# A change to a kernel

A Trainium2 kernel in raw Bass. Each change is traced through the code before it is run; then its result is given, and at the end why.

## The inputs

The reference program's inputs, by name, type and shape:

~~~text
x: float32 [8, 256, 128]
condB_deltat: float32 [8]
itok_B_0_15: int32 [8]
L0_cond_amplitudes: float32 [64]
L0_cond_frequencies: float32 [64]
L0_attn_ln_w: float32 [2, 128]
L0_attn_ln_b: float32 [2, 128]
L0_attn_Wk: float32 [2, 128, 128]
L0_attn_Wv: float32 [2, 128, 128]
L0_attn_Wr: float32 [2, 128, 128]
L0_attn_Wo: float32 [2, 128, 128]
L0_cond2_weight: float32 [16, 128, 128]
L0_cond2_bias: float32 [16, 128]
L0_ffn_wg: float32 [128, 8]
L0_ffn_w1: float32 [8, 128, 512]
L0_ffn_b1: float32 [8, 512]
L0_ffn_w2: float32 [8, 512, 128]
L0_ffn_b2: float32 [8, 128]
~~~

## The kernel

This version passes the check below. Parts that the changes do not touch are left out, as marked.

~~~python
from contextlib import ExitStack
import concourse.bass as bass
from concourse import mybir
ALU = mybir.AluOpType
ACT = mybir.ActivationFunctionType
AX_X = mybir.AxisListType.X
F32 = mybir.dt.float32
BF16 = mybir.dt.bfloat16
F32R = mybir.dt.float32r
I32 = mybir.dt.int32
B, S, D = 8, 256, 128
J = 4
Q = 4
BT = B * S // Q
NL = 2
E, DFF = 8, 512
FC = DFF // D
NCAT = 16
NTOK = B * S
# ... lines 20 to 23 left out
GC = -(-CAP // 128)
# ... lines 25 to 27 left out
LAST_ORDER = [0, 1, 3, 2, 4]
ROW = 2 * D + 2
GATE, TOK = 2 * D, 2 * D + 1
# ... lines 31 to 39 stand in the diff
NT = Q * J
R_DT, R_AMP, R_FREQ = 0, NT, 2 * NT
NROT = 3 * NT
TWO_PI = 6.283185307179586
C1 = 6.28125
# ... lines 45 to 51 stand in the diff
            return ctx.enter_context(nc.sbuf_tensor(name, shape, dt))
        def sem(name):
            return ctx.enter_context(nc.semaphore(name))
        slots = nc.dram_tensor("slots", (SLOTS, ROW), F32).ap()
        room = sb("room", [128, 4 * Q * BT])
# ... lines 57 to 68 stand in the diff
        b2row = sb("b2row", [128, D])
        identf = sb("identf", [128, 128])
        before = sb("before", [128, 128], BF16)
        onesb = sb("onesb", [128, 128], BF16)
        none = sb("none", [128, 128], BF16)
        decay = sb("decay", [128, BT])
# ... lines 75 to 78 left out
        ranki = sb("ranki", [128, J, E], I32)
        rowi = sb("rowi", [128, 1], I32)
        pairi = sb("pairi", [128, 1], I32)
        sign = sb("sign", [128, 1])
        ang = sb("ang", [128, NT])
        turns = sb("turns", [128, 2, NT])
        red = sb("red", [128, 4, NT])
        sins = sb("sins", [128, 2, NT])
        cosr = sb("cosr", [128, 2, NT])
        amp = sb("amp", [128, NT])
        ac = sb("ac", [128, NT])
        asn = sb("asn", [128, NT])
        stats = sb("stats", [128, NSTEP, J, 6])
        mv = sb("mv", [128, NSTEP, J, 2])
        veps = sb("veps", [128, NSTEP, J])
        rstd = sb("rstd", [128, NSTEP, J])
        nmean = sb("nmean", [128, NSTEP, J])
        shift = sb("shift", [128, NSTEP, J])
        nrm = sb("nrm", [128, 2, J, D])
        xn = sb("xn", [128, 2, BT])
        vs = sb("vs", [128, 2, BT])
        th = sb("th", [128, 2, BT])
        kv = sb("kv", [128, 2, BT])
# ... lines 102 to 108 stand in the diff
        lexp = sb("lexp", [128, Q, J, E])
        lsum = sb("lsum", [128, Q, J])
# ... lines 111 to 113 left out
        base = sb("base", [128, Q, J])
# ... lines 115 to 118 left out
        slot = sb("slot", [128, Q, J], I32)
# ... lines 120 to 126 left out
        fin_end = ot_end + PAIRS * PC * D
        hid = room[:, 0:hid_end].rearrange("p (i f c) -> p i f c", i=2, f=FC)
# ... lines 129 to 139 stand in the diff
        wt_in = [sem(f"wt_in{l}") for l in range(NL)]
        wcat_in = [sem(f"wcat_in{b}") for b in range(B)]
        w1_in = [sem(f"w1_in{i}") for i in range(PAIRS)]
        w2_in = [sem(f"w2_in{i}") for i in range(PAIRS)]
        slots_empty = sem("slots_empty")
        zeroed, ident_ok, tri_ok, consts_ok, iotas_ok = (sem("zeroed"), sem("ident_ok"), sem("tri_ok"),
# ... lines 146 to 151 stand in the diff
        sx_ok, h_ok = sem("sx_ok"), sem("h_ok")
        nmean_ok, shift_ok, nrm_a, nrm_p = sem("nmean_ok"), sem("shift_ok"), sem("nrm_a"), sem("nrm_p")
        stat_step, mv_ok, veps_ok, rstd_ok, tp_ok, xn_ok = (
            sem("stat_step"), sem("mv_ok"), sem("veps_ok"), sem("rstd_ok"), sem("tp_ok"), sem("xn_ok"))
# ... lines 156 to 170 stand in the diff
        rest_got = [sem(f"rest_got{i}") for i in range(PAIRS)]
        w1h_ok, w1l_ok = sem("w1h_ok"), sem("w1l_ok")
        g_tp, gh_ok, gl_ok, hid_mm, hid_a, hid_v, out_mm, ot_ok, o_tp, fin_ok, out_done = (
            sem("g_tp"), sem("gh_ok"), sem("gl_ok"), sem("hid_mm"), sem("hid_a"), sem("hid_v"), sem("out_mm"),
            sem("ot_ok"), sem("o_tp"), sem("fin_ok"), sem("out_done"))
        x_q = x.rearrange("(q p) (j d) -> q p j d", q=Q, j=J)
        xs_q = xs.rearrange("(q p) (j d) -> q p j d", q=Q, j=J)
        out_q = out.rearrange("(q p j) d -> q p j d", q=Q, j=J)
        slots_p = slots.rearrange("(i c p) w -> i p c w", c=PC, p=128)
        gather_cols = [slice(0, GC * 128), slice(GC * 128, 2 * CAP)]
        def hid_parts(e):
            return [FC * e + fc for fc in range(FC)]
        block = ctx.enter_context(nc.Block())
# ... lines 184 to 203 stand in the diff
                             ).then_inc(slots_empty, 16)
            for i in range(PAIRS):
                sp.dma_start(w1_sb[:, 2 * i:2 * i + 2, :], w1[:, 2 * i:2 * i + 2, :]).then_inc(w1_in[i], 16)
                sp.dma_start(w2_sb[:, 2 * i:2 * i + 2, :, :], w2[:, 2 * i:2 * i + 2, :, :]).then_inc(w2_in[i], 16)
            sp.dma_start(b2row[:, :], b2_last.to_broadcast([128, D])).then_inc(b2_in, 16)
# ... lines 209 to 215 stand in the diff
                    sp.dma_start(got[:, i, GC:PC, 0:D], slots_p[i][:, GC:PC, 0:D]).then_inc(in_got[i], 16)
                else:
                    sp.dma_start(got[:, i, :, 0:D], slots_p[i][:, :, 0:D]).then_inc(in_got[i], 16)
                sp.dma_start(got[:, i, :, D:ROW], slots_p[i][:, :, D:ROW]).then_inc(rest_got[i], 16)
        @block.gpsimd
        def _(pool):
            pool.memset(onesb[:, :], 1.0).then_inc(consts_ok, 1)
            pool.memset(warm[:, :], 1.0).then_inc(consts_ok, 1)
# ... lines 224 to 231 stand in the diff
                               pattern=[[-1, 128]], channel_multiplier=1).then_inc(ident_ok, 1)
            pool.wait_ge(empty_ok, 1)
            pool.iota(empty[:, TOK:TOK + 1].bitcast(I32), pattern=[[0, 1]], base=NOBODY, channel_multiplier=0
# ... lines 235 to 238 left out
            def power(n):
# ... lines 240 to 242 left out
                pool.tensor_tensor(rstd[:, n, :], veps[:, n, :], mhalf[:, :], ALU.pow).then_inc(rstd_ok, 1)
                pool.wait_ge(rstd_ok, n + 1)
                pool.wait_ge(nmean_ok, n + 1)
                pool.tensor_tensor(shift[:, n, :], nmean[:, n, :], rstd[:, n, :], ALU.mult).then_inc(shift_ok, 1)
            def normalize(n):
# ... lines 248 to 250 left out
                for j in range(NORM_A, J):
                    last = pool.tensor_scalar(nrm[:, n % 2, j, :], h[:, n % Q, j, :], rstd[:, n, j:j + 1],
                                              shift[:, n, j:j + 1], ALU.mult, ALU.add)
                last.then_inc(nrm_p, 1)
            def add_x(q):
                pool.wait_ge(res_ok, q + 1)
                pool.tensor_tensor(xh[:, q, :, :], h[:, q, :, :], xt[:, q, :, :], ALU.add).then_inc(xh_ok, 1)
            power(0)
            normalize(0)
            pool.iota(ranki[:, :, :], pattern=[[0, J], [-1, E]], base=E, channel_multiplier=0).then_inc(iotas_ok, 1)
            for q in range(Q):
                pool.iota(rows[:, q, :, TOK].bitcast(I32), pattern=[[1, J]], base=BT * q, channel_multiplier=J
# ... lines 263 to 265 left out
            pool.memset(before[:, :], 1.0).then_inc(zeroed, 1)
            pool.memset(none[:, :], 0.0).then_inc(tri_ok, 1)
# ... lines 268 to 273 stand in the diff
            normalize(3)
            for n in range(Q, NSTEP):
# ... lines 276 to 278 left out
            def scatter(q):
                pool.wait_ge(slot_ok, q + 1)
                pool.wait_ge(gate_ok, q + 1)
                pool.wait_ge(yrow_ok, q + 1)
                if q == 0:
                    pool.wait_ge(slots_empty, 16 * PAIRS)
                    pool.wait_ge(iotas_ok, 2 + Q)
# ... lines 286 to 292 stand in the diff
            for i in range(PAIRS):
                for n, c in enumerate(LAST_ORDER if i == PAIRS - 1 else range(PC)):
                    pool.wait_ge(fin_ok, PC * i + n + 1)
                    pool.indirect_dma_start(
                        out, bass.IndirectOffsetOnAxis(ap=got[:, i, c, TOK:TOK + 1].bitcast(I32), axis=0),
                        fin[:, i, c, :], None, bounds_check=NTOK - 1, oob_is_err=False).then_inc(out_done, 16)
            pool.wait_ge(out_done, 16 * PAIRS * PC)
# ... lines 300 to 313 stand in the diff
                if n >= 2:
                    act.wait_ge(tp_ok, n - 1)
                for j in range(NORM_A):
                    last = act.activation(nrm[:, n % 2, j, :], h[:, n % Q, j, :], ACT.Identity,
                                          bias=shift[:, n, j:j + 1], scale=rstd[:, n, j:j + 1])
                last.then_inc(nrm_a, 1)
            def evac_xn(n):
# ... lines 321 to 327 left out
                act.activation(xn[:, n % 2, :], psT[:, :], ACT.Identity,
                               bias=par[:, P_LNB + l:P_LNB + l + 1], scale=par[:, P_LNW + l:P_LNW + l + 1]
                               ).then_inc(xn_ok, 1)
            def evac_v(n):
# ... lines 332 to 334 left out
                act.activation(vs[:, n % 2, :], psV[:, :], ACT.Copy, scale=0.5 * (1.0 - DECAY)).then_inc(vs_ok, 1)
            def evac_r(n):
# ... lines 337 to 339 left out
                act.activation(th[:, n % 2, :], psR[:, :], ACT.Tanh, scale=0.5).then_inc(th_ok, 1)
            def post_x1t(q):
                act.wait_ge(x1_tp, q + 1)
# ... lines 343 to 398 stand in the diff
                if e % 2 == 0:
                    act.wait_ge(w1_in[e // 2], 16)
                act.activation(w1h[:, e, :], w1_sb[:, e, :], ACT.Copy).then_inc(w1h_ok, 1)
            def gather_t(i):
                if i >= 2:
                    act.wait_ge(hid_mm, 2 * FC * (i - 1))
                for part, cols in enumerate(gather_cols):
                    act.wait_ge(g_tp, 2 * i + part + 1)
                    act.activation(gh[:, i % 2, cols], bank[part][:, 0:cols.stop - cols.start], ACT.Copy
                                   ).then_inc(gh_ok, 1)
            def relu(e, parts=None):
                for n in parts or hid_parts(e)[0::2]:
# ... lines 411 to 413 left out
                    act.activation(hid[:, e % 2, n % FC, :], bank[2 + n % 3][:, 0:CAP], ACT.Relu,
                                   bias=par[:, P_B1 + n:P_B1 + n + 1]).then_inc(hid_a, 1)
            def out_t(e):
# ... lines 417 to 420 left out
                act.activation(ot[:, (e // 2) % 2, (e % 2) * CAP:(e % 2) * CAP + w], bank[5][:, 0:w], ACT.Identity,
                               bias=par[:, P_B2 + e:P_B2 + e + 1]).then_inc(ot_ok, 1)
# ... lines 423 to 436 left out
        def _(pe):
            def transposes(n):
# ... lines 439 to 442 left out
                else:
                    pe.wait_ge(xn_ok, n)
                for j in range(J):
                    last = pe.transpose(psT[:, j * 128:(j + 1) * 128], nrm[:, n % 2, j, :], identf[:, :])
                last.then_inc(tp_ok, 1)
            def project_v(n):
                l = n // Q
                if n % Q == 0:
                    pe.wait_ge(wt_in[l], 16)
                pe.wait_ge(xn_ok, n + 1)
                if n >= 1:
                    pe.wait_ge(vs_ok, n)
                pe.matmul(psV[:, :], wt[:, l, 1, :], xn[:, n % 2, :], start=True, stop=True).then_inc(v_mm, 1)
            def project_r(n):
                l = n // Q
                if n >= 1:
                    pe.wait_ge(th_ok, n)
                pe.matmul(psR[:, :], wt[:, l, 2, :], xn[:, n % 2, :], start=True, stop=True).then_inc(r_mm, 1)
            def project_k(n):
                l = n // Q
                if n >= 1:
                    pe.wait_ge(kv_ok, n)
                pe.matmul(psK[:, :], wt[:, l, 0, :], xn[:, n % 2, :], start=True, stop=True).then_inc(k_mm, 1)
            def mix_out(n):
# ... lines 467 to 469 left out
                    pe.wait_ge(res_ok, n)
                for j in range(J):
# ... lines 472 to 519 stand in the diff
                              start=(n == 0), stop=False)
                pe.wait_ge(hot_ok, q + 1)
                if q == 0:
                    pe.matmul(before_ps[:, :, :], before[:, :], hot[:, q, :, :], start=True, stop=False)
                for j in range(J - 1):
                    pe.matmul(before_ps[:, j + 1:J, :], onesb[:, :],
                              hot[:, q, j, :].unsqueeze(1).to_broadcast([128, J - 1 - j, E]),
                              start=False, stop=False, skip_group_check=True)
                last = pe.matmul(before_ps[:, :, :], none[:, :] if q == 0 else before[:, :], hot[:, q, :, :],
                                 start=False, stop=True)
                last.then_inc(before_ok, 1)
# ... lines 531 to 540 stand in the diff
            for n in range(NSTEP - 3):
                transposes(n + 2)
                mix_out(n)
# ... lines 544 to 576 stand in the diff
                    pe.wait_ge(first_got, 16)
                else:
                    pe.wait_ge(in_got[i], 16)
                    pe.wait_ge(gl_ok, 2 * i)
                for c in range(PC):
                    if i == 0 and c == GC:
                        pe.wait_ge(in_got[i], 16)
                    last = pe.transpose(bank[c // GC][:, (c % GC) * 128:(c % GC + 1) * 128], got[:, i, c, 0:D],
                                        identf[:, :])
                    if c in (GC - 1, PC - 1):
                        last.then_inc(g_tp, 1)
            def hidden(e, parts=None):
# ... lines 589 to 592 left out
                for n in parts or hid_parts(e):
                    if n >= 3:
                        pe.wait_ge(hid_v if (n - 3) % 2 else hid_a, (n - 3) // 2 + 1)
                    rows_f = slice((n % FC) * 128, (n % FC + 1) * 128)
# ... lines 597 to 602 left out
            def outer(e, width=CAP):
# ... lines 604 to 607 left out
                for n in hid_parts(e):
                    pe.wait_ge(hid_v if n % 2 else hid_a, n // 2 + 1)
                    last = pe.matmul(bank[5][:, 0:width], w2_sb[:, e, n % FC, :], hid[:, e % 2, n % FC, 0:width],
                                     start=(n % FC == 0), stop=(n % FC == FC - 1))
                last.then_inc(out_mm, 1)
            def direct(c):
                first = c * 128 - CAP
                for n in hid_parts(E - 1):
                    pe.wait_ge(hid_v if n % 2 else hid_a, n // 2 + 1)
                    last = pe.matmul(bank[c - 3][:, 0:D], hid[:, (E - 1) % 2, n % FC, first:first + 128],
                                     w2_sb[:, E - 1, n % FC, :], start=(n % FC == 0), stop=(n % FC == FC - 1))
                last.then_inc(direct_mm, 1)
            def back(e):
# ... lines 621 to 624 left out
                for n, c in enumerate(CHUNKS[e % 2][:1] if e == E - 1 else CHUNKS[e % 2]):
                    last = pe.transpose(bank[6 + e % 2][:, n * 128:(n + 1) * 128],
# ... lines 627 to 632 stand in the diff
                hidden(e + 1)
                if e:
# ... lines 635 to 649 left out
        def _(dve):
            steps = {}
            def link(ins, s):
                steps[s.name] = steps.get(s.name, 0) + 1
                ins.then_inc(s, 1)
                dve.wait_ge(s, steps[s.name])
            dve.memset(empty[:, :], 0.0).then_inc(empty_ok, 1)
            dve.wait_ge(iotas_ok, 1)
            link(dve.tensor_scalar(pairi[:, :], rowi[:, :], 2, None, ALU.bitwise_and), sign_step)
            dve.tensor_scalar(sign[:, :], pairi[:, :], -1.0, None, ALU.add)
            dve.wait_ge(rot_in, 16)
            link(dve.tensor_tensor(ang[:, :], rot[:, R_DT:R_DT + NT], rot[:, R_FREQ:R_FREQ + NT], ALU.mult), ang_step)
            link(dve.tensor_scalar(turns[:, 0, :], ang[:, :], 1.0 / TWO_PI, ROUND, ALU.mult, ALU.add), ang_step)
            link(dve.tensor_scalar(turns[:, 1, :], turns[:, 0, :], -ROUND, None, ALU.add), ang_step)
            link(dve.scalar_tensor_tensor(red[:, 0, :], turns[:, 1, :], -C1, ang[:, :], ALU.mult, ALU.add), ang_step)
            link(dve.scalar_tensor_tensor(red[:, 1, :], turns[:, 1, :], -C2, red[:, 0, :], ALU.mult, ALU.add),
                 ang_step)
# ... lines 667 to 678 stand in the diff
                dve.wait_ge(sx_ok, J * q + j + 1)
                dve.scalar_tensor_tensor(h[:, q, j, :], xt[:, q, j, :], ac[:, J * q + j:J * q + j + 1],
                                         sx[:, q, j, :], ALU.mult, ALU.add).then_inc(h_ok, 1)
            def tile_stats(n, j):
                dve.bn_stats(stats[:, n, j, :], h[:, n % Q, j, :]).then_inc(stat_step, 1)
            def gather_stats(n):
# ... lines 685 to 688 left out
                dve.tensor_scalar(veps[:, n, :], mv[:, n, :, 1], EPS, None, ALU.add).then_inc(veps_ok, 1)
                dve.tensor_scalar(nmean[:, n, :], mv[:, n, :, 0], -1.0, None, ALU.mult).then_inc(nmean_ok, 1)
            def rotate_stats(q):
                rotate(q, 0)
                for j in range(1, J):
                    rotate(q, j)
                    dve.wait_ge(h_ok, J * q + j)
                    tile_stats(q, j - 1)
                dve.wait_ge(h_ok, J * q + J)
                tile_stats(q, J - 1)
                gather_stats(q)
# ... lines 700 to 704 left out
            def times(n):
                dve.wait_ge(k_mm, n + 1)
                dve.wait_ge(vs_ok, n + 1)
                dve.tensor_tensor(kv[:, n % 2, :], psK[:, :], vs[:, n % 2, :], ALU.mult).then_inc(kv_ok, 1)
            def scan(n):
# ... lines 710 to 712 left out
                dve.tensor_tensor_scan(st[:, n % 2, :], decay[:, :], kv[:, n % 2, :], 0.0, ALU.mult, ALU.add
                                       ).then_inc(st_ok, 1)
            def gate_y(n):
# ... lines 716 to 719 left out
                dve.scalar_tensor_tensor(y[:, n % 2, :], th[:, n % 2, :], 1.0, st[:, n % 2, :], ALU.add, ALU.mult
                                         ).then_inc(y_ok, 1)
            def residual(n):
                q = n % Q
                dve.wait_ge(wo_ok, n + 1)
                ps = psO[:, :].rearrange("p (j d) -> p j d", j=J)
                if n < Q:
                    dve.wait_ge(nrm_a, n + 1)
                    dve.wait_ge(nrm_p, n + 1)
                    dve.tensor_tensor(h[:, q, :, :], ps, h[:, q, :, :], ALU.add).then_inc(res_ok, 1)
                else:
# ... lines 731 to 741 stand in the diff
                if q == 0:
                    dve.wait_ge(rank_ok, 1)
                dve.scalar_tensor_tensor(key[:, q, :, :], ldif[:, q, :, :], 0.0, rank[:, :, :],
                                         ALU.is_ge, ALU.mult).then_inc(key_ok, 1)
            def gate_first(q):
                dve.wait_ge(key_ok, q + 1)
                dve.tensor_reduce(kmax[:, q, :], key[:, q, :, :], AX_X, ALU.max).then_inc(kmax_ok, 1)
            def gate_hot(q):
                dve.wait_ge(kmax_ok, q + 1)
                dve.tensor_tensor(hot[:, q, :, :], key[:, q, :, :],
                                  kmax[:, q, :].unsqueeze(2).to_broadcast([128, J, E]), ALU.is_equal
                                  ).then_inc(hot_ok, 1)
                dve.tensor_scalar(base[:, q, :], kmax[:, q, :], -float(CAP), float(SLOTS), ALU.mult, ALU.add
                                  ).then_inc(base_ok, 1)
            def gate_sum(q):
                dve.wait_ge(lexp_ok, q + 1)
                dve.tensor_reduce(lsum[:, q, :], lexp[:, q, :, :], AX_X, ALU.add).then_inc(lsum_ok, 1)
            def gate_value(q):
                dve.wait_ge(lsum_ok, q + 1)
                dve.reciprocal(rows[:, q, :, GATE], lsum[:, q, :]).then_inc(gate_ok, 1)
            def place_sel(q):
                dve.wait_ge(before_ok, q + 1)
                dve.wait_ge(hot_ok, q + 1)
                dve.tensor_tensor(sel[:, q, :, :], before_ps, hot[:, q, :, :], ALU.mult).then_inc(sel_ok, 1)
            def place_pos(q):
                dve.wait_ge(sel_ok, q + 1)
                dve.tensor_reduce(pos[:, q, :], sel[:, q, :, :], AX_X, ALU.add).then_inc(pos_ok, 1)
            def place_slot(q):
                dve.wait_ge(pos_ok, q + 1)
                dve.wait_ge(base_ok, q + 1)
                dve.tensor_scalar(over[:, q, :], pos[:, q, :], float(CAP), float(SKIP), ALU.is_ge, ALU.mult
                                  ).then_inc(over_ok, 1)
                dve.tensor_tensor(place_in[:, q, :], pos[:, q, :], base[:, q, :], ALU.add).then_inc(place_ok, 1)
                dve.wait_ge(over_ok, q + 1)
                dve.wait_ge(place_ok, q + 1)
                dve.tensor_tensor(slot[:, q, :], over[:, q, :], place_in[:, q, :], ALU.add).then_inc(slot_ok, 1)
# ... lines 778 to 783 left out
            def place(q):
                place_sel(q)
                gate_sum(q)
# ... lines 787 to 794 stand in the diff
            rotate_stats(Q - 1)
            dve.wait_ge(iotas_ok, 2)
            dve.tensor_copy(rank[:, :, :], ranki[:, :, :]).then_inc(rank_ok, 1)
            for n in range(1, NSTEP):
                times(n)
                scan(n)
                residual(n - 1)
# ... lines 802 to 807 stand in the diff
            residual(7)
            gate_choice(1)
# ... lines 810 to 817 left out
            def gather_t(i):
                if i >= 2:
                    dve.wait_ge(hid_mm, 2 * FC * (i - 1))
                for part, cols in enumerate(gather_cols):
                    dve.wait_ge(gh_ok, 2 * i + part + 1)
                    dve.tensor_tensor(gl[:, i % 2, cols], bank[part][:, 0:cols.stop - cols.start], gh[:, i % 2, cols],
                                      ALU.subtract).then_inc(gl_ok, 1)
            def relu(e, parts=None):
                for n in parts or hid_parts(e)[1::2]:
# ... lines 827 to 829 left out
                    dve.tensor_scalar(hid[:, e % 2, n % FC, :], bank[2 + n % 3][:, 0:CAP],
                                      par[:, P_B1 + n:P_B1 + n + 1], 0.0, ALU.add, ALU.max).then_inc(hid_v, 1)
# ... lines 832 to 856 left out
            for c in (3, 4):
                dve.scalar_tensor_tensor(res_b2[:, c - 3, :], b2row[:, :], got[:, PAIRS - 1, c, GATE:GATE + 1],
                                         got[:, PAIRS - 1, c, D:2 * D], ALU.mult, ALU.add).then_inc(res_b2_ok, 1)
# ... lines 860 to 866 left out
def kernel(**inputs):
    import numpy as np
    import concourse.bacc as bacc
    from concourse.bass_utils import run_bass_kernel_spmd
    a = {k: np.asarray(v) for k, v in inputs.items()}
    def cols(v):
        return v.reshape(-1, D).T
    def tiles(v):
        return v.reshape(Q, J, 128, D).transpose(0, 2, 1, 3).reshape(Q * 128, BT)
    halves = np.arange(128)[:, None] // 4 + np.tile(np.arange(2) * 32, B)[None, :]
    laid = {
        "x": tiles(a["x"]),
        "xs": tiles(a["x"].reshape(-1, 2, 2, D)[:, ::-1]),
        "rot_par": np.concatenate([
# ... lines 881 to 892 stand in the diff
        "b2_last": a["L0_ffn_b2"][E - 1:E],
    }
    nc = bacc.Bacc("TRN2", target_bir_lowering=False, num_devices=1)
    arrays, args = {}, []
    for name, v in laid.items():
        v = np.ascontiguousarray(v)
        arrays[name] = v
        args.append(nc.dram_tensor(name, v.shape, mybir.dt.from_np(v.dtype), kind="ExternalInput").ap())
    out = nc.dram_tensor("out", (NTOK, D), F32, kind="ExternalOutput").ap()
    build(nc, *args, out)
    r = run_bass_kernel_spmd(nc, [arrays], core_ids=[0])
    return r.results[0]["out"].reshape(Q, 128, J, D).transpose(0, 2, 1, 3).reshape(B, S, D)
~~~

## The check

Each version is built for the chip and then run in the instruction-level simulator with its race detector on. The run must end, and the outputs must be finite and agree with the reference within bounds. A version can fail by a data race, a semaphore race, a deadlock, NaN or inf, wrong values, a read of memory that it has not written, or a refusal by the build. The simulator fills memory that was never written with NaN and refuses most reads of bytes that still belong to an earlier tile. The race detector takes semaphore waits and drains, with what follows from them, as order. Queue order serves between TensorE's matmuls and transposes, except in the row-tile case below; on another engine it does not order a compute instruction's write after an earlier compute instruction's read, whatever the distance. It also counts as data races, when nothing orders them, two engines on one PSUM bank and 32-partition quadrant, reads included; two matmuls from different row tiles of one tiling mode into one bank and quadrant; and two Pool instructions in which different Q7 cores both read or both write the same 16 partitions, the cores being counted from each operand's start partition. A wait on an engine's compute instruction covers its earlier compute instructions. Most reads of SBUF or PSUM bytes last written under another tensor's name are refused, padding included.

## Change 1, to the kernel above

~~~diff
--- before.py
+++ after.py
@@ -31,9 +31,11 @@
 NOBODY = 1 << 20
 DECAY = 0.95
 EPS = 1e-5
-WARM_START = 31
-WARM = 46
+WARM_START = 24
+WARM = 20
+WARM_GATHER = 10
 NORM_A = 3
+LIN = D + E
 NSTEP = Q * NL
 P_LNW, P_LNB, P_B1, P_B2 = 0, NL, 2 * NL, 2 * NL + E * FC
 NPAR = P_B2 + E
@@ -45,7 +47,7 @@
 C2 = TWO_PI - C1
 PI_IN = 3.1415925
 ROUND = 12582912.0
-def build(nc, x, xs, rot_par, itok, params, wqkv, w_cat, wg, w1, w2, b2_last, out):
+def build(nc, x, xs, rot_par, itok, params, wqkv, w_cat, b_cat, wg, w1, w2, b2_last, out):
     ctx = ExitStack()
     with ctx:
         def sb(name, shape, dt=F32):
@@ -57,12 +59,21 @@
         def stream(i):
             return room[:, i * Q * BT:(i + 1) * Q * BT].rearrange("p (q j d) -> p q j d", q=Q, j=J)
         xt, sx, h, xh = stream(0), stream(1), stream(2), stream(3)
-        xst = sb("xst", [128, Q, J, D])
         rot = sb("rot", [128, NROT])
         par = sb("par", [128, NPAR])
-        tok_id = sb("tok_id", [1, B], I32)
+        tok_id = sb("tok_id", [1, 2 * B], I32)
+        tok_col = sb("tok_col", [2 * B, 1], I32)
         wt = sb("wt", [128, NL, 4, D])
-        wcat = sb("wcat", [128, B, D + 1])
+        wcat = sb("wcat", [128, B, D + LIN])
+        brow = sb("brow", [2 * B, LIN])
+        bcol = sb("bcol", [128, 2 * B])
+        bhi = sb("bhi", [2 * B, LIN], F32R)
+        blow = sb("blow", [2 * B, LIN])
+        bias = sb("bias", [2 * B, LIN], F32R)
+        pick = sb("pick", [2 * B, B])
+        pickr = sb("pickr", [2 * B, B], F32R)
+        lower = sb("lower", [128, 1])
+        flip = sb("flip", [128, 1])
         wg_sb = sb("wg_sb", [128, E])
         w1_sb = sb("w1_sb", [128, E, DFF])
         w2_sb = sb("w2_sb", [128, E, FC, D])
@@ -102,7 +113,6 @@
         st = sb("st", [128, 2, BT])
         y = sb("y", [128, 2, BT])
         x1t = sb("x1t", [128, 2, BT])
-        yt = sb("yt", [128, 2, BT])
         rows = sb("rows", [128, Q, J, ROW])
         lmax = sb("lmax", [128, Q, J])
         ldif = sb("ldif", [128, Q, J, E])
@@ -129,11 +139,18 @@
         ot = room[:, hid_end:ot_end].rearrange("p (i c) -> p i c", i=2)
         res_b2 = room[:, fin_end:fin_end + 2 * D].rearrange("p (i d) -> p i d", i=2)
         fin = room[:, ot_end:fin_end].rearrange("p (i c d) -> p i c d", i=PAIRS, c=PC)
-        bank = [ctx.enter_context(nc.psum_tensor(f"bank{i}", [128, 512], F32)) for i in range(8)]
-        psT, psK, psV, psR, psO, psX, psY, psS = bank
-        lin_ps = [t[:, BT // 2:BT] for t in (psY, psX)]
-        logits = psS[:, 0:J * E].rearrange("p (j e) -> p j e", j=J)
-        before_ps = psS[:, J * E:2 * J * E].rearrange("p (j e) -> p j e", j=J)
+        bank = [ctx.enter_context(nc.psum_tensor(f"bank{i}", [128, 512], F32)) for i in range(6)]
+        lin_banks = ctx.enter_context(nc.psum_tensor("lin_banks", [128, 2, 512], F32))
+        bank += [lin_banks[:, i, :] for i in range(2)]
+        psT, psK, psV, psR, psO, psX = bank[:6]
+        lin_ps = lin_banks[:, :, 0:2 * LIN].rearrange("p b (h c) -> p b h c", h=2)
+        logits = lin_ps[:, :, :, D:LIN]
+        before_ps = psT[:, 0:J * E].rearrange("p (j e) -> p j e", j=J)
+        wcg_ps = psX[:, 0:B * E].rearrange("p (b e) -> p b e", b=B)
+        bcol_ps = psX[:, B * E:B * E + 2 * B]
+        bwg_ps = psX[0:2 * B, B * E + 2 * B:B * E + 2 * B + E]
+        def by_half(t):
+            return t.rearrange("p (b h) e -> p b h e", b=2)
         x_in = [sem(f"x_in{q}") for q in range(Q)]
         xs_in = [sem(f"xs_in{q}") for q in range(Q)]
         rot_in, tok_in, par_in, wg_in = sem("rot_in"), sem("tok_in"), sem("par_in"), sem("wg_in")
@@ -146,6 +163,10 @@
                                                          sem("consts_ok"), sem("iotas_ok"))
         rank_ok = sem("rank_ok")
         empty_ok, tables_ok, sign_step = sem("empty_ok"), sem("tables_ok"), sem("sign_step")
+        tokc_in, brow_in, pick_ok, pickr_ok = sem("tokc_in"), sem("brow_in"), sem("pick_ok"), sem("pickr_ok")
+        wcg_mm, wcg_ok, bcol_tp, bcol_ok, bwg_mm, bwg_ok = (sem("wcg_mm"), sem("wcg_ok"), sem("bcol_tp"),
+                                                            sem("bcol_ok"), sem("bwg_mm"), sem("bwg_ok"))
+        lower_ok, bias_step, bias_ok = sem("lower_ok"), sem("bias_step"), sem("bias_ok")
         ang_step, angles_ok, sin_ok, cos_step, amp_ok, rot_ok, ac_ok = (
             sem("ang_step"), sem("angles_ok"), sem("sin_ok"), sem("cos_step"), sem("amp_ok"), sem("rot_ok"),
             sem("ac_ok"))
@@ -156,15 +177,15 @@
         v_mm, r_mm, k_mm, vs_ok, th_ok, kv_ok, st_ok, y_ok, wo_ok, res_ok, xh_ok = (
             sem("v_mm"), sem("r_mm"), sem("k_mm"), sem("vs_ok"), sem("th_ok"), sem("kv_ok"), sem("st_ok"),
             sem("y_ok"), sem("wo_ok"), sem("res_ok"), sem("xh_ok"))
-        x1_tp, x1t_ok, lin_ok, yt_ok, yrow_tp, yrow_ok, logit_ok = (
-            sem("x1_tp"), sem("x1t_ok"), sem("lin_ok"), sem("yt_ok"), sem("yrow_tp"), sem("yrow_ok"), sem("logit_ok"))
+        x1_tp, x1t_ok, lin_ok, yrow_ok = sem("x1_tp"), sem("x1t_ok"), sem("lin_ok"), sem("yrow_ok")
         lmax_ok, ldif_ok, lexp_ok, lsum_ok, gate_ok, key_ok, kmax_ok, hot_ok = (
             sem("lmax_ok"), sem("ldif_ok"), sem("lexp_ok"), sem("lsum_ok"), sem("gate_ok"), sem("key_ok"),
             sem("kmax_ok"), sem("hot_ok"))
         base_ok, before_ok, sel_ok, pos_ok, over_ok, place_ok, slot_ok = (
             sem("base_ok"), sem("before_ok"), sem("sel_ok"), sem("pos_ok"), sem("over_ok"), sem("place_ok"),
             sem("slot_ok"))
-        scattered, out_first = sem("scattered"), sem("out_first")
+        scattered = [sem(f"scattered{q}") for q in range(Q)]
+        out_first = sem("out_first")
         first_got = sem("first_got")
         in_got = [sem(f"in_got{i}") for i in range(PAIRS)]
         b2_in, direct_mm, res_b2_ok = sem("b2_in"), sem("direct_mm"), sem("res_b2_ok")
@@ -184,20 +205,25 @@
         @block.sync
         def _(sp):
             sp.dma_start(rot[:, :], rot_par).then_inc(rot_in, 16)
-            for q in range(2):
-                sp.dma_start(xt[:, q, :, :], x_q[q]).then_inc(x_in[q], 16)
+            sp.dma_start(xt[:, 0, :, :], x_q[0]).then_inc(x_in[0], 16)
+            sp.dma_start(tok_id[:, :], itok).then_inc(tok_in, 16)
+            sp.dma_start(xt[:, 1, :, :], x_q[1]).then_inc(x_in[1], 16)
+            sp.dma_start(wt[:, 0, :, :], wqkv[:, 0, :, :]).then_inc(wt_in[0], 16)
             sp.dma_start(par[:, :], params).then_inc(par_in, 16)
-            sp.dma_start(wt[:, 0, :, :], wqkv[:, 0, :, :]).then_inc(wt_in[0], 16)
-            for q in range(2, Q):
-                sp.dma_start(xt[:, q, :, :], x_q[q]).then_inc(x_in[q], 16)
-            sp.dma_start(tok_id[:, :], itok).then_inc(tok_in, 16)
+            sp.dma_start(wg_sb[:, :], wg).then_inc(wg_in, 16)
+            sp.dma_start(xt[:, 2, :, :], x_q[2]).then_inc(x_in[2], 16)
+            def fetch_category(b):
+                cat = sp.value_load(tok_id[0:1, b:b + 1], min_val=0, max_val=NCAT - 1)
+                sp.dma_start(wcat[:, b, 0:2 * D], w_cat[bass.ds(cat, 1), :, :].rearrange("c d e -> (c d) e")
+                             ).then_inc(wcat_in[b], 16)
+            sp.wait_ge(tok_in, 16)
+            for b in range(4):
+                fetch_category(b)
+            sp.dma_start(xt[:, 3, :, :], x_q[3]).then_inc(x_in[3], 16)
+            sp.dma_start(tok_col[:, :], itok.rearrange("o b -> b o")).then_inc(tokc_in, 16)
+            for b in range(4, B):
+                fetch_category(b)
             sp.dma_start(wt[:, 1, :, :], wqkv[:, 1, :, :]).then_inc(wt_in[1], 16)
-            sp.dma_start(wg_sb[:, :], wg).then_inc(wg_in, 16)
-            sp.wait_ge(tok_in, 16)
-            for b in range(B):
-                cat = sp.value_load(tok_id[0:1, b:b + 1], min_val=0, max_val=NCAT - 1)
-                sp.dma_start(wcat[:, b, :], w_cat[bass.ds(cat, 1), :, :].rearrange("c d e -> (c d) e")
-                             ).then_inc(wcat_in[b], 16)
             sp.wait_ge(empty_ok, 2)
             for i in range(PAIRS):
                 sp.dma_start(slots_p[i], empty[:, :].unsqueeze(1).to_broadcast([128, PC, ROW])
@@ -209,7 +235,8 @@
             for q in range(Q):
                 sp.wait_ge(res_ok, Q + q + 1)
                 sp.dma_start(out_q[q], rows[:, q, :, D:2 * D]).then_inc(out_first, 16)
-            sp.wait_ge(scattered, 16 * Q * J)
+            for q in range(Q):
+                sp.wait_ge(scattered[q], 16 * J)
             for i in range(PAIRS):
                 if i == 0:
                     sp.dma_start(got[:, i, 0:GC, 0:D], slots_p[i][:, 0:GC, 0:D]).then_inc(first_got, 16)
@@ -224,8 +251,9 @@
             pool.iota(rowi[:, :], pattern=[[0, 1]], base=0, channel_multiplier=1).then_inc(iotas_ok, 1)
             pool.memset(mhalf[:, :], -0.5).then_inc(consts_ok, 1)
             pool.wait_ge(rot_in, 16)
-            pool.tensor_tensor(amp[:, :], rot[:, R_AMP:R_AMP + NT], rot[:, R_DT:R_DT + NT], ALU.pow
-                               ).then_inc(amp_ok, 1)
+            for some in (slice(0, J), slice(J, NT)):
+                pool.tensor_tensor(amp[:, some], rot[:, R_AMP:R_AMP + NT][:, some], rot[:, R_DT:R_DT + NT][:, some],
+                                   ALU.pow).then_inc(amp_ok, 1)
             pool.memset(identf[:, :], 0.0).then_inc(zeroed, 1)
             pool.wait_ge(zeroed, 1)
             pool.affine_select(out=identf[:, :], in_=identf[:, :], compare_op=ALU.not_equal, fill=1.0, base=0,
@@ -268,6 +296,14 @@
             pool.wait_ge(zeroed, 2)
             pool.affine_select(out=before[:, :], in_=before[:, :], compare_op=ALU.is_gt, fill=0.0, base=0,
                                pattern=[[1, 128]], channel_multiplier=-1).then_inc(tri_ok, 1)
+            pool.wait_ge(tokc_in, 16)
+            pool.indirect_dma_start(brow[:, 0:D], None, b_cat, bass.IndirectOffsetOnAxis(ap=tok_col[:, 0:1], axis=0)
+                                    ).then_inc(brow_in, 16)
+            pool.memset(pick[:, :], 0.0).then_inc(pick_ok, 1)
+            for half in range(2):
+                pool.wait_ge(pick_ok, half + 1)
+                pool.affine_select(out=pick[:, :], in_=pick[:, :], compare_op=ALU.not_equal, fill=1.0,
+                                   base=-B * half, pattern=[[-1, B]], channel_multiplier=1).then_inc(pick_ok, 1)
             power(2)
             normalize(2)
             power(3)
@@ -286,7 +322,7 @@
                 for j in range(J):
                     pool.indirect_dma_start(slots, bass.IndirectOffsetOnAxis(ap=slot[:, q, j:j + 1], axis=0),
                                             rows[:, q, j, :], None, bounds_check=SLOTS - 1, oob_is_err=False
-                                            ).then_inc(scattered, 16)
+                                            ).then_inc(scattered[q], 16)
             for q in range(Q):
                 scatter(q)
             pool.wait_ge(out_first, 16 * Q)
@@ -300,14 +336,14 @@
         @block.scalar
         def _(act):
             for q in range(Q):
-                act.dma_start(xst[:, q, :, :], xs_q[q]).then_inc(xs_in[q], 16)
+                act.dma_start(sx[:, q, :, :], xs_q[q]).then_inc(xs_in[q], 16)
             act.preload_act_table(ACT.Sin)
             act.wait_ge(angles_ok, 1)
             act.activation(sins[:, :, :], red[:, 2:4, :], ACT.Sin).then_inc(sin_ok, 1)
-            def swap(q):
+            def swap(q, tiles):
                 act.wait_ge(xs_in[q], 16)
-                for j in range(J):
-                    act.activation(sx[:, q, j, :], xst[:, q, j, :], ACT.Copy,
+                for j in tiles:
+                    act.activation(sx[:, q, j, :], sx[:, q, j, :], ACT.Copy,
                                    scale=asn[:, J * q + j:J * q + j + 1]).then_inc(sx_ok, 1)
             def normalize(n):
                 act.wait_ge(shift_ok, n + 1)
@@ -343,56 +379,50 @@
                 if q >= 2:
                     act.wait_ge(lin_ok, 2 * q - 2)
                 act.activation(x1t[:, q % 2, :], psX[:, :], ACT.Copy).then_inc(x1t_ok, 1)
-            def post_yt(q):
-                if q >= 2:
-                    act.wait_ge(logit_ok, q - 1)
-                    act.wait_ge(yrow_tp, q - 1)
+            def post_rows(q):
+                act.wait_ge(ldif_ok, q + 1)
                 for b2 in range(2):
-                    act.wait_ge(lin_ok, 2 * q + b2 + 1)
-                    last = act.activation(yt[:, q % 2, b2 * S:(b2 + 1) * S], lin_ps[b2], ACT.Identity,
-                                          bias=wcat[:, 2 * q + b2, D:D + 1])
-                last.then_inc(yt_ok, 1)
-            def post_rows(q):
-                act.wait_ge(yrow_tp, q + 1)
-                act.activation(rows[:, q, :, 0:D], psT[:, :].rearrange("p (j d) -> p j d", j=J), ACT.Copy
-                               ).then_inc(yrow_ok, 1)
+                    last = act.activation(rows[:, q, 2 * b2:2 * b2 + 2, 0:D], lin_ps[:, b2, :, 0:D], ACT.Copy)
+                last.then_inc(yrow_ok, 1)
             def post_exp(q):
                 act.wait_ge(ldif_ok, q + 1)
                 act.activation(lexp[:, q, :, :], ldif[:, q, :, :], ACT.Exp).then_inc(lexp_ok, 1)
+            def category_gate():
+                act.wait_ge(wcg_mm, 1)
+                act.activation(wcat[:, :, 2 * D:D + LIN], wcg_ps, ACT.Copy).then_inc(wcg_ok, 1)
             act.wait_ge(rot_ok, 1)
-            swap(0)
+            swap(0, range(J))
             act.preload_act_table(ACT.Exp)
-            swap(1)
+            act.wait_ge(rot_ok, 2)
+            swap(1, range(J))
             normalize(0)
+            swap(2, range(2))
             evac_xn(0)
-            swap(2)
+            swap(2, range(2, J))
             evac_v(0)
             normalize(1)
             evac_r(0)
             evac_xn(1)
-            swap(3)
+            swap(3, range(J))
             for n in range(2, NSTEP):
                 normalize(n)
                 evac_v(n - 1)
                 evac_r(n - 1)
                 evac_xn(n)
-                if n == NSTEP - 1:
-                    post_x1t(0)
+                if n == 2:
+                    category_gate()
+            post_x1t(0)
             evac_v(7)
-            post_yt(0)
             evac_r(7)
+            post_x1t(1)
             post_exp(0)
-            post_x1t(1)
             post_rows(0)
-            post_yt(1)
+            post_x1t(2)
             post_exp(1)
-            post_x1t(2)
             post_rows(1)
-            post_yt(2)
             post_x1t(3)
             post_exp(2)
             post_rows(2)
-            post_yt(3)
             post_exp(3)
             post_rows(3)
             def split_w1(e):
@@ -472,48 +502,53 @@
                     last = pe.matmul(psO[:, j * 128:(j + 1) * 128], y[:, n % 2, j * 128:(j + 1) * 128], wt[:, l, 3, :],
                                      start=True, stop=True)
                 last.then_inc(wo_ok, 1)
+            def category_gate(b):
+                if b == 0:
+                    pe.wait_ge(wg_in, 16)
+                pe.wait_ge(wcat_in[b], 16)
+                return pe.matmul(wcg_ps[:, b, :], wcat[:, b, 0:D], wg_sb[:, :], start=True, stop=True)
+            def bias_columns():
+                pe.wait_ge(brow_in, 16)
+                pe.wait_ge(wcg_ok, 1)
+                pe.transpose(bcol_ps, brow[:, 0:D], identf[0:2 * B, 0:2 * B]).then_inc(bcol_tp, 1)
+            def bias_gate():
+                pe.wait_ge(bcol_ok, 1)
+                pe.matmul(bwg_ps, bcol[:, :], wg_sb[:, :], start=True, stop=True).then_inc(bwg_mm, 1)
             def post_x1(q):
                 pe.wait_ge(res_ok, Q + q + 1)
-                if q >= 1:
-                    pe.wait_ge(yt_ok, q)
+                if q == 0:
+                    pe.wait_ge(bwg_ok, 1)
+                else:
+                    pe.wait_ge(x1t_ok, q)
                 for j in range(J):
                     last = pe.transpose(psX[:, j * 128:(j + 1) * 128], rows[:, q, j, D:2 * D], identf[:, :])
                 last.then_inc(x1_tp, 1)
             def post_linear(q):
-                pe.wait_ge(x1t_ok, q + 1)
-                if q >= 1:
-                    pe.wait_ge(yt_ok, q)
-                for b2 in range(2):
-                    pe.wait_ge(wcat_in[2 * q + b2], 16)
-                    pe.matmul(lin_ps[b2], wcat[:, 2 * q + b2, 0:D], x1t[:, q % 2, b2 * S:(b2 + 1) * S],
-                              start=True, stop=True).then_inc(lin_ok, 1)
-            def post_yrow(q):
-                pe.wait_ge(yt_ok, q + 1)
                 if q == 0:
-                    pe.wait_ge(xn_ok, NSTEP)
+                    pe.wait_ge(bias_ok, 1)
+                    pe.wait_ge(pickr_ok, 1)
                 else:
                     pe.wait_ge(yrow_ok, q)
+                for b2 in range(2):
+                    b = 2 * q + b2
+                    pe.matmul(lin_ps[:, b2, :, :], pickr[:, b:b + 1].to_broadcast([2 * B, 128]),
+                              bias[:, :].unsqueeze(1).to_broadcast([2 * B, 2, LIN]), start=True, stop=True)
+                pe.wait_ge(x1t_ok, q + 1)
                 for j in range(J):
-                    last = pe.transpose(psT[:, j * 128:(j + 1) * 128], yt[:, q % 2, j * 128:(j + 1) * 128],
-                                        identf[:, :])
-                last.then_inc(yrow_tp, 1)
-            def post_gate(q):
-                pe.wait_ge(yt_ok, q + 1)
-                if q == 0:
-                    pe.wait_ge(wg_in, 16)
-                else:
-                    pe.wait_ge(sel_ok, q)
-                for j in range(J):
-                    last = pe.matmul(logits[:, j, :], yt[:, q % 2, j * 128:(j + 1) * 128], wg_sb[:, :],
-                                     start=True, stop=True)
-                last.then_inc(logit_ok, 1)
+                    last = pe.matmul(lin_ps[:, j // 2, j % 2, :], x1t[:, q % 2, j * 128:(j + 1) * 128],
+                                     wcat[:, 2 * q + j // 2, D:D + LIN], start=False, stop=True,
+                                     skip_group_check=True)
+                    if j % 2:
+                        last.then_inc(lin_ok, 1)
             def keep_warm(count):
                 for _n in range(count):
                     pe.matmul(psK[:, :], onesb[:, :], warm[:, :], start=True, stop=True)
             def post_before(q):
                 if q == 0:
                     pe.wait_ge(tri_ok, 2)
-                pe.wait_ge(ldif_ok, q + 1)
+                    pe.wait_ge(xn_ok, NSTEP)
+                else:
+                    pe.wait_ge(sel_ok, q)
                 for n in range(q * J):
                     pe.matmul(before_ps[:, :, :], onesb[:, :],
                               hot[:, n // J, n % J, :].unsqueeze(1).to_broadcast([128, J, E]),
@@ -531,10 +566,15 @@
             pe.wait_ge(consts_ok, 2)
             keep_warm(WARM_START)
             transposes(0)
+            for b in range(4):
+                category_gate(b)
             project_v(0)
             project_k(0)
             project_r(0)
             transposes(1)
+            for b in range(4, B):
+                last = category_gate(b)
+            last.then_inc(wcg_mm, 1)
             project_v(1)
             project_r(1)
             project_k(1)
@@ -544,33 +584,29 @@
                 project_v(n + 2)
                 project_r(n + 2)
                 project_k(n + 2)
+                if n == 1:
+                    bias_columns()
+                if n == 2:
+                    bias_gate()
             transposes(7)
             post_x1(0)
             mix_out(5)
             project_v(7)
+            project_k(7)
+            project_r(7)
             post_linear(0)
-            project_r(7)
-            project_k(7)
-            post_gate(0)
             post_x1(1)
             mix_out(6)
-            post_yrow(0)
+            post_before(0)
             post_linear(1)
-            post_before(0)
-            post_gate(1)
             post_x1(2)
             mix_out(7)
-            post_yrow(1)
+            post_before(1)
             post_linear(2)
-            post_before(1)
             post_x1(3)
-            post_gate(2)
-            post_yrow(2)
+            post_before(2)
             post_linear(3)
-            post_before(2)
             keep_warm(3)
-            post_gate(3)
-            post_yrow(3)
             post_before(3)
             def gather_t(i):
                 if i == 0:
@@ -627,6 +663,10 @@
                                         ot[:, i % 2, c * 128:(c + 1) * 128], identf[:, :])
                 last.then_inc(o_tp, 1)
             keep_warm(WARM)
+            pe.wait_ge(scattered[Q - 2], 16 * J)
+            keep_warm(WARM)
+            pe.wait_ge(scattered[Q - 1], 16 * J)
+            keep_warm(WARM_GATHER)
             gather_t(0)
             hidden(0)
             for e in range(E - 2):
@@ -667,12 +707,15 @@
             dve.tensor_scalar(red[:, 2, :], red[:, 1, :], 0.5, None, ALU.mult)
             dve.tensor_scalar(red[:, 3, :], red[:, 1, :], PI_IN, -PI_IN, ALU.min, ALU.max).then_inc(angles_ok, 1)
             dve.wait_ge(sin_ok, 1)
-            dve.wait_ge(amp_ok, 1)
-            dve.scalar_tensor_tensor(asn[:, :], sins[:, 1, :], sign[:, 0:1], amp[:, :], ALU.mult, ALU.mult
-                                     ).then_inc(rot_ok, 1)
             link(dve.tensor_tensor(cosr[:, 0, :], sins[:, 0, :], sins[:, 0, :], ALU.mult), cos_step)
-            link(dve.tensor_scalar(cosr[:, 1, :], cosr[:, 0, :], -2.0, 1.0, ALU.mult, ALU.add), cos_step)
-            link(dve.tensor_tensor(ac[:, :], amp[:, :], cosr[:, 1, :], ALU.mult), ac_ok)
+            dve.tensor_scalar(cosr[:, 1, :], cosr[:, 0, :], -2.0, 1.0, ALU.mult, ALU.add).then_inc(cos_step, 1)
+            def rotation(part):
+                some = (slice(0, J), slice(J, NT))[part]
+                dve.wait_ge(amp_ok, part + 1)
+                dve.scalar_tensor_tensor(asn[:, some], sins[:, 1, some], sign[:, 0:1], amp[:, some],
+                                         ALU.mult, ALU.mult).then_inc(rot_ok, 1)
+                dve.wait_ge(cos_step, 2)
+                link(dve.tensor_tensor(ac[:, some], amp[:, some], cosr[:, 1, some], ALU.mult), ac_ok)
             def rotate(q, j):
                 if j == 0:
                     dve.wait_ge(x_in[q], 16)
@@ -731,11 +774,13 @@
                     dve.wait_ge(xh_ok, q + 1)
                     dve.tensor_tensor(rows[:, q, :, D:2 * D], ps, xh[:, q, :, :], ALU.add).then_inc(res_ok, 1)
             def gate_max(q):
-                dve.wait_ge(logit_ok, q + 1)
-                dve.tensor_reduce(lmax[:, q, :], logits, AX_X, ALU.max).then_inc(lmax_ok, 1)
+                dve.wait_ge(lin_ok, 2 * q + 2)
+                dve.tensor_reduce(lmax[:, q, :].rearrange("p (b h) -> p b h", b=2), logits, AX_X, ALU.max
+                                  ).then_inc(lmax_ok, 1)
             def gate_dif(q):
                 dve.wait_ge(lmax_ok, q + 1)
-                dve.tensor_tensor(ldif[:, q, :, :], logits, lmax[:, q, :].unsqueeze(2).to_broadcast([128, J, E]),
+                dve.tensor_tensor(by_half(ldif[:, q, :, :]), logits,
+                                  by_half(lmax[:, q, :].unsqueeze(2).to_broadcast([128, J, E])),
                                   ALU.subtract).then_inc(ldif_ok, 1)
             def gate_key(q):
                 dve.wait_ge(ldif_ok, q + 1)
@@ -787,8 +832,28 @@
                 place_pos(q)
                 gate_value(q)
                 place_slot(q)
-            for q in range(Q - 1):
-                rotate_stats(q)
+            def bias_column():
+                dve.wait_ge(bcol_tp, 1)
+                dve.tensor_copy(bcol[:, :], bcol_ps).then_inc(bcol_ok, 1)
+            def bias_parts():
+                dve.wait_ge(bwg_mm, 1)
+                dve.tensor_copy(brow[:, D:LIN], bwg_ps).then_inc(bwg_ok, 1)
+                dve.wait_ge(pick_ok, 3)
+                dve.tensor_copy(pickr[:, :], pick[:, :]).then_inc(pickr_ok, 1)
+                link(dve.tensor_scalar(lower[:, :], rowi[:, :], B, None, ALU.is_ge), lower_ok)
+                dve.tensor_scalar(flip[:, :], lower[:, :], -2.0, 1.0, ALU.mult, ALU.add).then_inc(lower_ok, 1)
+                dve.wait_ge(bwg_ok, 1)
+                dve.tensor_copy(bhi[:, :], brow[:, :]).then_inc(bias_step, 1)
+                dve.tensor_scalar(blow[:, :], brow[:, :], lower[0:2 * B, 0:1], None, ALU.mult).then_inc(bias_step, 1)
+                dve.wait_ge(bias_step, 2)
+                dve.wait_ge(lower_ok, 2)
+                dve.scalar_tensor_tensor(bias[:, :], bhi[:, :], flip[0:2 * B, 0:1], blow[:, :], ALU.mult, ALU.add
+                                         ).then_inc(bias_ok, 1)
+            rotation(0)
+            rotate_stats(0)
+            rotation(1)
+            rotate_stats(1)
+            rotate_stats(2)
             times(0)
             scan(0)
             gate_y(0)
@@ -802,6 +867,10 @@
                 gate_y(n)
                 if n + 3 < NSTEP:
                     norm_stats(n + 3)
+                if n == 3:
+                    bias_column()
+                if n == 4:
+                    bias_parts()
                 if n == 6:
                     gate_choice(0)
             place(0)
@@ -881,12 +950,13 @@
             np.tile(np.repeat(a["condB_deltat"], 2)[None, :], (128, 1)),
             a["L0_cond_amplitudes"][halves],
             a["L0_cond_frequencies"][halves]], axis=1),
-        "itok": a["itok_B_0_15"].reshape(1, B),
+        "itok": np.tile(a["itok_B_0_15"].reshape(1, B), (1, 2)),
         "params": np.concatenate([cols(a["L0_attn_ln_w"]), cols(a["L0_attn_ln_b"]), cols(a["L0_ffn_b1"]),
                                   cols(a["L0_ffn_b2"])], axis=1),
         "wqkv": np.stack([a["L0_attn_Wk"], a["L0_attn_Wv"], a["L0_attn_Wr"], a["L0_attn_Wo"]],
                          axis=1).transpose(3, 0, 1, 2),
-        "w_cat": np.concatenate([a["L0_cond2_weight"], a["L0_cond2_bias"][:, :, None]], axis=2),
+        "w_cat": np.concatenate([a["L0_cond2_weight"].transpose(0, 2, 1), a["L0_cond2_weight"]], axis=2),
+        "b_cat": a["L0_cond2_bias"],
         "wg": a["L0_ffn_wg"],
         "w1": a["L0_ffn_w1"].transpose(1, 0, 2),
         "w2": a["L0_ffn_w2"].reshape(E, FC, D, D).transpose(2, 0, 1, 3),
~~~

### Trace

1. Hunks in order.
- Constants: WARM_START 24, WARM 20, WARM_GATHER 10, LIN = 136.
- `build` gains `b_cat`.
- Buffers: `xst` and `yt` go; `tok_id` becomes [1,16]; `tok_col`, `brow`, `bcol`, `bhi`, `blow`, `bias`, `pick`, `pickr`, `lower`, `flip` are new; `wcat` is [128,8,264].
- PSUM: banks 6 and 7 become one tensor `lin_banks`. `logits` lies in it, `before_ps` in psT, and `wcg_ps`, `bcol_ps`, `bwg_ps` in psX.
- Semaphores: bias and category ones are added, `scattered` is one per q, and `yt_ok`, `yrow_tp`, `logit_ok` go.
- SP: DMA order, two groups of category fetches, `tok_col` load, waits on `scattered[q]`.
- Pool: `amp` in two parts, gather of `brow`, `pick`, scatter increments.
- ACT: `sx` loaded and scaled in place, `swap` in pieces, `category_gate`, `post_rows` from PSUM.
- PE: `category_gate`, `bias_columns`, `bias_gate`, new `post_linear`, new order at the end, waits on `scattered`.
- DVE: `rotation(part)`, logits by half, `bias_column`, `bias_parts`.
- Host: `itok` tiled twice, `w_cat` = W^T then W, `b_cat`.

2. Space and arguments. `xst` frees 8192 bytes per partition and `yt` 4096. `wcat` grows by 4320 and the bias buffers by about 2.4 KiB, so the sum falls. PSUM is 6 + 2 banks. The `laid` order puts `b_cat` between `w_cat` and `wg`, as `build` takes it.

3. In-place `sx`. ACT queues the DMA into `sx[:, q]`, and `swap` waits `xs_in[q]` 16, then reads and writes one identical slice. `sx_ok` rises in j order over swap(0), swap(1), swap(2, 0..1), swap(2, 2..3), swap(3), so rotate's wait for 4q+j+1 names the right tile.

4. Is the split rotation ordered? Pool raises `amp_ok` to 1 for columns 0..3 and to 2 for 4..15; `rotation(part)` waits part+1. The second cosine instruction raises `cos_step` to 2, and rotation waits 2. swap(0) follows `rot_ok` 1; swap(1) waits 2. DVE issues rotation(1) after rotate_stats(0), which needs only `sx_ok` 4 from swap(0), so no cycle. `ac` is linked on `ac_ok`. `sign` carries no increment, but later linked waits cover it.

5. Start-up order for deadlock. DVE rotate_stats(2) needs `sx_ok` 12, from ACT's swap(2, 2..3) after evac_xn(0). That needs PE transposes(0), which precedes the category matmuls. Those wait only `wg_in` and `wcat_in`, both raised by DMAs, those of `wcat_in` behind `tok_in`. DVE times(0) needs k_mm 1 and vs_ok 1, both before swap(3). This runs through.

6. psX. PE writes eight 8-column products into columns 0..63 and raises `wcg_mm` on the last. ACT reads after it and raises `wcg_ok`; `bias_columns` waits `wcg_ok` before writing columns 64..79. DVE reads after `bcol_tp`; `bias_gate` waits `bcol_ok` before columns 80..87. DVE reads these after `bwg_mm`, and post_x1(0) waits `bwg_ok`. Later post_x1(q) waits `x1t_ok` q. No two engines meet in the bank. Each product is one start=True matmul, so clearing bits loses no partial sum.

7. Category algebra. `wcat[:, b, 0:D]` is W^T as stationary, so the product is W @ wg, put at `2*D:D+LIN` = 256:264. The moving slice `D:D+LIN` = 128:264 is W | W@wg. ACT's columns and the DMA's 0:256 are disjoint. PE has waited every `wcat_in` in category_gate, and `wcg_ok` in bias_columns, so post_linear needs neither again.

8. Who writes `brow` before its reads? Pool waits `tokc_in` and gathers columns 0..127 under `brow_in`, which PE waits. DVE writes 128..135 after `bwg_mm`, then waits `bwg_ok` before reading all of it; the gather is covered through PE's `bwg_mm`. `pick_ok` is 1 after the memset and 2, 3 after the selects, which fill at p=b and p=b+8. DVE waits 3. `lower` is linked at 1, `flip` makes 2, `bias_step` 2 covers `bhi` and `blow`. Rows 0..7 hold hi, rows 8..15 hold brow-hi; both halves carry the same category because `itok` is tiled, so the two picked rows sum to the bias. All operands start at partition 0, so the quadrant warning does not apply. Matmul operands in F32R are both written by DVE in F32R.

9. Accumulation in `lin_ps`. For each b2, the start=True bias matmul writes 272 columns (1088 bytes) of one bank and sets their bits. Four start=False matmuls then add at [b2, h], 136 columns each; j=1 and j=3 raise `lin_ok`. Could the K=16 matmul count as a different row tile from the K=128 ones? Both start at partition 0 and the modes differ, so the rule about different row tiles of one mode is not met. That matmuls start and complete in program order is what the Trainium skill's TensorE page states.

10. Consumers of those banks. gate_max waits `lin_ok` 2q+2, so both banks are complete; gate_dif follows on `lmax_ok`; ACT's `post_rows` waits `ldif_ok` q+1, so ACT and DVE reads never overlap. PE's next bias matmul waits `yrow_ok` q, after both ACT reads. The logits operands have three free dimensions (2, 2, 8), and only one comes from PSUM. `x1t` slot reuse at q=2 waits `lin_ok` 2, at q=3 waits 4, which is right.

11. `before_ps` in psT. post_before(0) waits `xn_ok` 8, after the evacuation of transposes(7). Later ones wait `sel_ok` q; `hot_ok` q+1 remains. No other engine reads psT until gather_t, which comes after `scattered[3]` and so after `slot_ok` and `yrow_ok`. Banks 6 and 7 in `back` are cleared by the same wait.

12. Tail deadlock. DVE n=6: times(6) frees project_k(7), then gate_choice(0) wants `lin_ok` 2. PE post_linear(0) needs `bias_ok` (DVE n=4), `x1t_ok` 1 and projections 7, whose inputs are `kv_ok` 7, `vs_ok` 7, `th_ok` 7 and `xn_ok` 8, all earlier. `x1t_ok` 1 follows post_x1(0), which needs res_ok 5 from residual(4) at n=5. DVE n=7: residual(6) wants mix_out(6), with `y_ok` 7 given at n=6. place(0) wants post_before(0), hot_ok 1 done, and lexp_ok 1, where ACT has passed post_x1t(1). residual(7) wants mix_out(7) behind post_linear(1) (`yrow_ok` 1, from post_rows(0)) and post_x1(2) (res_ok 7). Each is met. post_before(2) wants `sel_ok` 2 and `hot_ok` 3, and the inputs of both are issued before it. DVE lines 810 to 817 are left out; an order with gate_choice(3) ahead of place(1) or gate_choice(2) would block.

13. Bias steps: DVE n=3 needs PE's iteration n=1 and ACT's `category_gate` at n=2. PE iteration 1 wants only kv_ok 3 and `res_ok` 1. No cycle.

14. Warm matmuls write psK. keep_warm(3) follows post_x1(3), waiting `res_ok` 8, behind times(7) on DVE. The `scattered` waits depend on Pool, which waits nothing from PE after them. project_k(7) before project_r(7) changes no `xn` reuse, as there is no step 8.

15. Weighing: no fault was found. The riskiest new access is the F32R bias matmul, with zero-step stationary, opening the group in `lin_banks`; it is closed by `pe.wait_ge(yrow_ok, q)` and by `bias_ok`/`pickr_ok`. What remains open is a builder rule on its operands and the unseen DVE order. The forecast is a pass.

Verdict before the run: it passes the check (chance of passing: 81 in 100).

### Result

The version passed the check. It also gave the right result on a Trainium2 chip.

## Why change 1 passed

A near version failed with a semaphore race:

~~~text
SemaphoreRace: PE (I-1064) waits for semaphore $202 scattered >= 128, which can be met by Pool (I-327) (incremented it to 16), Pool (I-330) (incremented it to 32), Pool (I-333) (incremented it to 48), Pool (I-336) (incremented it to 64), Pool (I-342) (incremented it to 80), Pool (I-345) (incremented it to 96), Pool (I-348) (incremented it to 112), Pool (I-351) (incremented it to 128) and also by Pool (I-342) (incremented it to 80), Pool (I-345) (incremented it to 96), Pool (I-348) (incremented it to 112), Pool (I-351) (incremented it to 128), Pool (I-357) (incremented it to 144), Pool (I-360) (incremented it to 160), Pool (I-363) (incremented it to 176), Pool (I-366) (incremented it to 192): [cut]
~~~

From that version to this one:

~~~diff
--- before.py
+++ after.py
@@ -33,6 +33,6 @@
 EPS = 1e-5
 WARM_START = 24
-WARM = 12
-WARM_STEP = 4
+WARM = 20
+WARM_GATHER = 10
 NORM_A = 3
 LIN = D + E
@@ -185,5 +185,6 @@
             sem("base_ok"), sem("before_ok"), sem("sel_ok"), sem("pos_ok"), sem("over_ok"), sem("place_ok"),
             sem("slot_ok"))
-        scattered, out_first = sem("scattered"), sem("out_first")
+        scattered = [sem(f"scattered{q}") for q in range(Q)]
+        out_first = sem("out_first")
         first_got = sem("first_got")
         in_got = [sem(f"in_got{i}") for i in range(PAIRS)]
@@ -235,5 +236,6 @@
                 sp.wait_ge(res_ok, Q + q + 1)
                 sp.dma_start(out_q[q], rows[:, q, :, D:2 * D]).then_inc(out_first, 16)
-            sp.wait_ge(scattered, 16 * Q * J)
+            for q in range(Q):
+                sp.wait_ge(scattered[q], 16 * J)
             for i in range(PAIRS):
                 if i == 0:
@@ -321,5 +323,5 @@
                     pool.indirect_dma_start(slots, bass.IndirectOffsetOnAxis(ap=slot[:, q, j:j + 1], axis=0),
                                             rows[:, q, j, :], None, bounds_check=SLOTS - 1, oob_is_err=False
-                                            ).then_inc(scattered, 16)
+                                            ).then_inc(scattered[q], 16)
             for q in range(Q):
                 scatter(q)
@@ -662,8 +664,8 @@
                 last.then_inc(o_tp, 1)
             keep_warm(WARM)
-            for n in range(2 * J, Q * J + 1):
-                pe.wait_ge(scattered, 16 * n)
-                keep_warm(WARM_STEP)
-            keep_warm(WARM_STEP)
+            pe.wait_ge(scattered[Q - 2], 16 * J)
+            keep_warm(WARM)
+            pe.wait_ge(scattered[Q - 1], 16 * J)
+            keep_warm(WARM_GATHER)
             gather_t(0)
             hidden(0)
~~~

The weak point is the new pair of PE waits in the middle of the scatters. In the near version all 16 scatters incremented one `scattered`, and PE looped over `pe.wait_ge(scattered, 16 * n)` for n = 8 to 16.

The message names the first wait, 128. It can be met by the eight DMAs I-327 to I-351, or by the eight from I-342 to I-366, likely quarters 1 and 2 while quarter 0 is still open. No wait orders the increments of these DMAs on the shared semaphore. The DMA page of the Trainium skill gives the same rule: DMAs in flight that share a semaphore can fill each other's count.

Now `.then_inc(scattered[q], 16)` puts four DMAs on each semaphore. Both PE waits and all the `sp` waits ask for `16 * J` = 64, the full total, which only all four can give. The base kernel also had one `scattered`, but its only printed wait was `16 * Q * J` = 256, again the full total.

The near PE waits only paced `keep_warm`, and the last one asked for 256, so wrong data on a chip looks unlikely; not run.

The other new risks are closed by printed waits: `bias_ok` and `pickr_ok` guard the operands of the bias matmul, `yrow_ok` guards the reuse of `lin_banks`, and `xn_ok` and then `sel_ok` guard `before_ps` in psT.

The trace in hindsight. The forecast was right, resting on steps 8 to 12, but the semaphore race over `scattered` was never tested; steps 11 and 14 use those waits without asking which increments can meet them.

Step 11, "No other engine reads psT until gather_t": DVE reads `before_ps` there in `place_sel`, guarded by `before_ok` and `sel_ok`.

Step 13, "wants only kv_ok 3 and `res_ok` 1": iteration 1 also needs `nrm_a` 4, `nrm_p` 4, `y_ok` 2, `vs_ok` 3, `th_ok` 3, `xn_ok` 4, and `brow_in` and `wcg_ok` in `bias_columns`.

Step 14, "waits nothing from PE after them": Pool later waits `fin_ok`, which depends on PE; the scatters are issued earlier, so no cycle forms.

The pass settles the operand doubt of step 15 and the left-out DVE order on which step 12 rested.

To carry over. When a change adds a wait partway through a run of DMAs that share one semaphore, check whether a later DMA's increments, ordered neither after the wait nor after the increments it counts, could meet the count; if so, give each waited group its own semaphore and wait for that group's full total.
